# A change to a kernel

A Trainium2 kernel in raw Bass. Each change is traced through the code before it is run; then its result is given, and at the end why.

## The inputs

From the reference program:

~~~python
kernel_name = 'mk_hybrid_d1_jaxref_r8_16f0fa'
~~~

The reference program's inputs, by name, type and shape:

~~~text
L0_attn_a_x: float32 [8, 512, 128]
L0_attn_a_in_proj_w: float32 [512, 128]
L0_attn_a_sel_proj_w: float32 [2072, 128]
L0_attn_a_out_proj_w: float32 [128, 512]
L0_attn_a_A_log: float32 [8]
L0_attn_a_dt_bias: float32 [8]
L0_attn_a_rms_weight: float32 [512]
L0_attn_b_in_proj_w: float32 [384, 128]
L0_attn_b_in_proj_b: float32 [384]
L0_attn_b_out_proj_w: float32 [128, 128]
L0_attn_b_out_proj_b: float32 [128]
L0_ffn_weight: float32 [128, 128]
L0_ffn_alpha: float32 [1]
L0_ffn_bias: float32 [128]
~~~

## The kernel

This version passes the check below. Parts that the changes do not touch are left out, as marked.

~~~python
from contextlib import ExitStack
import numpy as np
import concourse.bass as bass
from concourse import mybir
F32 = mybir.dt.float32
ALU = mybir.AluOpType
ACT = mybir.ActivationFunctionType
AX = mybir.AxisListType
BF16 = mybir.dt.bfloat16
F32R = mybir.dt.float32r
P = 128
NB = 8
NC = 4
NT = NB * NC
H = 8
HH = 4
N = 128
PD = 64
D = 128
UNITS = 2 * NB
AH = 16
AD = D // AH
BIAS_Q, BIAS_KV, BIAS_F, BIAS_O = 0, 4 * D, 8 * D, 12 * D
BIAS = 16 * D
BIAS_IN = 5 * D
SC = 48
COS, SIN, BAND, SW, CD = 0, 8, 16, 32, 40
EPS_LN, EPS_RMS = 1e-5, 1e-6
TERNARY = 0.7
TWO_PI = 2.0 * np.pi
ROUND = 1.5 * 2.0 ** 23
POS = 3
WARM_STATS, WARM_NORM, WARM_SCALARS, WARM_ANGLE, WARM_VALUES, WARM_LAST = 4, 1, 4, 2, 3, 2
USES = [[("T", g), ("F", g), ("T", 2 + g), ("KV", 2 * g), ("KV", 2 * g + 1), ("Q", g),
         ("T", 4 + g), ("O", g), ("T", 6 + g), ("F", 2 + g)] for g in range(2)]
VSTEPS = ["stats0", "var0", "stats1", "var1", "max", "sub", "sum", "rec", "onorm", "stats2", "var2"]
GSTEPS = ["ms", "rr"] + [f"{n}{k}" for k in range(3) for n in ("ve", "nm", "rs", "sh")]
XSTEPS = ["x1", "ffn0", "attn", "ffn1"]
PLACE = {"rr:0": 41, "load:0": 41.01, "x1:0": 43, "var0:0": 44, "rs0:0": 45, "xn0:0": 46, "T0": 47, "F0": 47.01,
         "addF0": 47.02, "load:1": 48, "var1:0": 48.01, "rs1:0": 50, "xn1:0": 50.01, "T2": 51, "KV0": 52,
         "kvout0": 52.01, "rr:1": 52.02, "KV1": 53, "x1:1": 53.01, "kvout1": 54, "var0:1": 54.01, "Q0": 61.02,
         "rs0:1": 56, "xn0:1": 56.01, "T1": 57, "F1": 58, "addF1": 58.01, "var1:1": 59.01, "rs1:1": 60,
         "xn1:1": 61.01, "T3": 62, "KV2": 63, "kvout2": 63.01, "KV3": 64, "kvout3": 64.01, "Q1": 66,
         "prod0": 67.01, "prod1": 67.02, "red0": 68,
         "red1": 69, "prod2": 69.01, "prod3": 70, "red2": 70.01, "red3": 70.02, "prod4": 71, "softmax:0": 71.01,
         "prod5": 72, "red4": 72.01, "exp:0": 72.02, "red5": 73, "prod6": 73.01, "prod7": 73.02, "red6": 74,
         "norms:0": 74.01, "prod8": 74.02, "red7": 74.03, "prod9": 74.04, "softmax:1": 74.05, "red8": 75,
         "exp:1": 75.01, "prod10": 75.02, "red9": 76, "norms:1": 76.01, "red10": 77, "prod11": 77.01, "red11": 78,
         "onorm:0": 78.01, "prod12": 78.02, "T4": 79, "prod13": 79.01, "red12": 79.02, "red13": 80, "prod14": 80.01,
         "prod15": 80.02, "red14": 81, "O0": 81.01, "red15": 81.02, "onorm:1": 82, "addO0": 82.01, "var2:0": 83,
         "T5": 83.01, "rs2:0": 83.02, "xn2:0": 84, "O1": 84.01, "addO1": 85, "T6": 85.01, "var2:1": 86, "F2": 86.01,
         "addF2": 87, "store:0": 88, "rs2:1": 88.01, "xn2:1": 90, "T7": 91, "F3": 92, "addF3": 94, "store:1": 95}
def place(pieces, name, emit):
    pieces.append((PLACE[name], emit))
    pieces.sort(key=lambda piece: piece[0])
def at_pos(pieces, pos, c):
    for at, emit in pieces:
        if int(at) == pos:
            emit(c)
def run_chunks(eng, step, pieces, finish=None):
    for k in range(UNITS):
        step(0, k, pieces, first=True)
    with eng.Fori(1, NC - 1) as c:
        for k in range(UNITS):
            step(c, k, pieces)
    for k in range(UNITS):
        step(NC - 1, k, pieces, last=True)
    if finish:
        finish(NC - 1)
    for pos in range(POS * UNITS, 2 * POS * UNITS):
        at_pos(pieces, pos, NC - 1)
def at_step(pieces, c, k, sub):
    if not (isinstance(c, int) and c == 0):
        at_pos(pieces, POS * (UNITS + k) + sub, c - 1)
    at_pos(pieces, POS * k + sub, c)
def v_step(name, c):
    return len(VSTEPS) * c + VSTEPS.index(name) + 1
def g_step(name, c):
    return len(GSTEPS) * c + GSTEPS.index(name) + 1
def x_step(name, c):
    return len(XSTEPS) * c + XSTEPS.index(name) + 1
def half_of(use):
    return use[1] // 2 if use[0] == "KV" else use[1] % 2
def use_done(use, c):
    uses = USES[half_of(use)]
    return len(uses) * c + uses.index(use) + 1
def has_state(c, k):
    return not (isinstance(c, int) and c == NC - 1 and k >= 0)
def numbered(steps):
    return {name: at + 1 for at, name in enumerate(steps) if name is not None}
PA = numbered(["scal_w"] + [n for c in range(NC + 1) for n in
# ... lines 92 to 95 left out
PV = numbered(["even"] + [n for c in range(NC + 1) for n in
# ... lines 97 to 102 left out
PP = numbered(["scal_w"] + [n for c in range(NC + 1) for n in
# ... lines 104 to 106 left out
def pi_parts():
    c1 = 6.28125
    c2 = float(np.float32(np.round((TWO_PI - c1) * 2.0 ** 21) / 2.0 ** 21))
    return c1, c2, float(np.float32(TWO_PI - c1 - c2))
def hybrid_block(nc, x, in_w, sel_w, out_w, a_log, dt_bias, rms_w, qkv_w, qkv_b, ob_w, ob_b, f_w, f_alpha, f_b, out):
    ctx = ExitStack()
    with ctx:
        def sb(name, shape):
            return ctx.enter_context(nc.sbuf_tensor(name, shape, F32))
        def sem(name):
            return ctx.enter_context(nc.semaphore(name))
        def after(eng, s, count):
            if not isinstance(count, int) or count > 0:
                eng.wait_ge(s, count)
        x_rows = x.rearrange("b (c t) d -> c t b d", c=NC)
        out_rows = out.rearrange("b (c t) d -> c t b d", c=NC)
        alpha_rows = nc.dram_tensor("alpha_rows", [NT * H, P], F32, kind="Internal").ap()
        xT_rows = nc.dram_tensor("xT_rows", [NT, D, P], F32, kind="Internal").ap()
        decay_rows = nc.dram_tensor("decay_rows", [NT * H, P], F32, kind="Internal").ap()
# ... lines 126 to 137 left out
        w_sel_hi = ctx.enter_context(nc.sbuf_tensor("w_sel_hi", [P, 2 * H * N], F32R))
        w_sel_lo = ctx.enter_context(nc.sbuf_tensor("w_sel_lo", [P, 2 * H * N], F32R))
        w_in_hi = ctx.enter_context(nc.sbuf_tensor("w_in_hi", [P, H * PD], F32R))
        w_in_lo = ctx.enter_context(nc.sbuf_tensor("w_in_lo", [P, H * PD], F32R))
# ... lines 142 to 145 left out
        bias3 = ctx.enter_context(nc.sbuf_tensor("bias3", [3, BIAS], BF16))
        ones3 = ctx.enter_context(nc.sbuf_tensor("ones3", [3, P], BF16))
# ... lines 148 to 175 left out
        ks = area[:, 0:1024].rearrange("p (s e) -> p s e", s=NB)
        vals = area[:, 2048:3072].rearrange("p (e r) -> p e r", r=NB)
        xres = area[:, 3072:4096].rearrange("p (s d) -> p s d", s=NB)
        xn = area[:, 4096:5120].rearrange("p (s d) -> p s d", s=NB)
        xnT_f = area[:, 5120:6144].rearrange("p (s d) -> p s d", s=NB)
        prod = area[:, 6144:8192].rearrange("p (k e) -> p k e", k=2)
        att = area[:, 8192:9216]
        att_s = att.rearrange("p (s h r) -> p s h r", s=NB, r=NB)
# ... lines 184 to 193 left out
        def two(name, cols):
            t = sb(name, [P, 2, cols])
            return [t[:, 0], t[:, 1]]
        xt = two("xt", P)
        xt_hi_both = ctx.enter_context(nc.sbuf_tensor("xt_hi", [P, 2, P], F32R))
        xt_lo_both = ctx.enter_context(nc.sbuf_tensor("xt_lo", [P, 2, P], F32R))
        xt_hi, xt_lo = [xt_hi_both[:, k] for k in range(2)], [xt_lo_both[:, k] for k in range(2)]
        sct = two("sct", SC)
        arow = two("arow", H * P)
        drow = two("drow", 4 * P)
        bc, bs, cc_, cs = ([turned[:, 1024 * m + 512 * k:1024 * m + 512 * k + 512] for k in range(2)] for m in range(4))
# ... lines 205 to 219 left out
        ps = ctx.enter_context(nc.psum_tensor("ps", [P, 8, 512], F32))
        BK_B, BK_C, BK_T, BK_G, BK_Y, BK_F0, BK_M, BK_F1 = range(8)
        BK_F = (BK_F0, BK_F1)
# ... lines 223 to 228 left out
        xT_stored, xh_act, xl_dve = sem("xT_stored"), sem("xh_act"), sem("xl_dve")
        packed_done = sem("packed_done")
        xt_in, sct_in = [sem("xt_in0"), sem("xt_in1")], [sem("sct_in0"), sem("sct_in1")]
        arow_in, drow_in = [sem("arow_in0"), sem("arow_in1")], [sem("drow_in0"), sem("drow_in1")]
        b_pe, c_pe, u_pe, tb_pe, tc_pe, g_pe = (sem(n) for n in ("b_pe", "c_pe", "u_pe", "tb_pe", "tc_pe", "g_pe"))
        y_pe, s_pe, o_pe = sem("y_pe"), sem("s_pe"), sem("o_pe")
        bc_dve, l_dve, m_dve, yi_dve, y_dve = (sem(n) for n in ("bc_dve", "l_dve", "m_dve", "yi_dve", "y_dve"))
        s_dve, q_dve, o_dve = (sem(n) for n in ("s_dve", "q_dve", "o_dve"))
        bs_act, c_act, bT_act, cT_act, u_act, ysq_act = (sem(n) for n in ("bs_act", "c_act", "bT_act", "cT_act", "u_act", "ysq_act"))
        band_pool, bn_pool, cn_pool, wu_pool = sem("band_pool"), sem("bn_pool"), sem("cn_pool"), sem("wu_pool")
        f_red, f_prod = sem("f_red"), sem("f_prod")
        fx_in, rows_free, f_pe, f_q, f_T, f_x, f_exp, f_v, f_g, f_n = ([sem(f"{n}{g}") for g in range(2)] for n in (
            "fx_in", "rows_free", "f_pe", "f_q", "f_T", "f_x", "f_exp", "f_v", "f_g", "f_n"))
        block = ctx.enter_context(nc.Block())
        def bank(k):
            return ps[:, k, :]
        def half(g):
            return slice(4 * g, 4 * g + 4)
# ... lines 247 to 249 left out
        def tiles(a):
            return a.rearrange("p (j h) -> p j h", h=H)
        @block.sync
        def _(sp):
# ... lines 254 to 256 left out
            def spread(v, n):
                return v.unsqueeze(0).broadcast_to([P, n])
            smalls = [(dtb[:], spread(dt_bias, H)), (alog[:], spread(a_log, H)),
                      (alpha_c[:], spread(f_alpha, 1))]
            for dst, src in smalls:
                sp.dma_start(dst, src).then_inc(ld_small, 16)
            with nc.allow_non_contiguous_dma("four columns of weights"):
                sp.dma_start(rms_c[:], rms_w.rearrange("(j p) -> p j", p=P)).then_inc(ld_small, 16)
            sp.dma_start(bias_row[:, 0:3 * D], qkv_b.unsqueeze(0)).then_inc(ld_bias, 16)
            sp.dma_start(bias_row[:, 3 * D:4 * D], f_b.unsqueeze(0)).then_inc(ld_bias, 16)
            sp.dma_start(bias_row[:, 4 * D:5 * D], ob_b.unsqueeze(0)).then_inc(ld_bias, 16)
            for j in range(2):
                sp.dma_start(sel_raw[N // 2 * j:N // 2 * (j + 1)],
                             sel_w[0:2 * H * N, :].rearrange("(r p j) d -> j p r d", j=2, p=N // 2)[j]).then_inc(ld_sel, 16)
            for dst, src in [(in_raw, in_w.rearrange("(r p) d -> p r d", p=P)), (out_raw, out_w),
                             (qkv_raw, qkv_w.rearrange("(r p) d -> p r d", p=P)), (ob_raw, ob_w), (f_raw, f_w)]:
                sp.dma_start(dst, src).then_inc(ld_w, 16)
            for c in range(NC):
                sp.wait_ge(pa, PA["T", c, 1])
                sp.dma_start(xT_rows[NB * c:NB * (c + 1)].rearrange("j d t -> d j t"), xnT[:, NB * c:NB * (c + 1), :]).then_inc(xT_stored, 16)
            sp.wait_ge(bias_split, 5)
            for k, part in enumerate(bias_parts):
                for at, src, n in ((BIAS_Q, 0, 1), (BIAS_KV, D, 2), (BIAS_F, 3 * D, 1), (BIAS_O, 4 * D, 1)):
                    sp.dma_start(bias3[k:k + 1, at:at + 4 * D].rearrange("o (r d) -> o r d", d=n * D),
                                 part[:, src:src + n * D].unsqueeze(1).broadcast_to([1, 4 // n, n * D])).then_inc(bias_in, 16)
            sp.wait_ge(pa, PA["rows"])
            for k in range(2):
                sp.dma_start(alpha_rows[P * k:P * (k + 1), :], rows_sb[:, 0, k, :]).then_inc(rows_stored, 16)
                sp.dma_start(decay_rows[P * k:P * (k + 1), :], rows_sb[:, 1, k, :]).then_inc(rows_stored, 16)
            def tile_loads(c, b):
# ... lines 287 to 291 left out
                sp.dma_start(arow[i2], alpha_of_tile[tile].unsqueeze(0)
                             .broadcast_to([P, H * P])).then_inc(arow_in[i2], 16)
                after(sp, y_dve, 2 * (tile - 2) + 2)
                if has_state(c, 2 * (b - 2)):
                    after(sp, s_dve, 2 * (tile - 2) + 2)
                sp.dma_start(sct[i2], packed[:, tile, :]).then_inc(sct_in[i2], 16)
                rows = decay_of_tile[tile]
                for k in range(2):
                    sp.dma_start(drow[i2][64 * k:64 * k + 64].rearrange("p (r t) -> p r t", t=P),
                                 rows[k].unsqueeze(0).broadcast_to([64, 4, P])).then_inc(drow_in[i2], 16)
            sp.wait_ge(pv, PV["packed"])
            sp.wait_ge(pa, PA["packed"])
# ... lines 304 to 312 left out
        def f_alone(use, c):
            name = use[0] + str(use[1])
            return isinstance(c, int) and c == NC - 1 and PLACE[name] >= POS * UNITS
        def f_bank(use, c):
            g = half_of(use)
            if use[0] == "T" or not f_alone(use, c):
                return bank(BK_F[g])
            return bank([(BK_B, BK_C), (BK_G, BK_Y)][g][use[1] % 2 if use[0] == "KV" else 0])
        def q_bank(g):
            return bank(BK_F[g])
        @block.gpsimd
        def _(pool):
            def select(t, src, base, mult, step, op, fill):
                return pool.affine_select(out=t, in_=src, compare_op=op, fill=fill, base=base,
                                          pattern=[[step, P]], channel_multiplier=mult)
# ... lines 328 to 363 left out
            def rotate(dst, by_cos, by_sin):
                out, zc, zs = (a.rearrange("p (h j n) -> p j h n", h=HH, j=2) for a in (dst, by_cos, by_sin))
                pool.tensor_tensor(out[:, 0], zc[:, 0], zs[:, 1], ALU.subtract)
                return pool.tensor_tensor(out[:, 1], zc[:, 1], zs[:, 0], ALU.add)
            def add_b(c, k):
                h, n = k % 2, UNITS * c + k
                pool.wait_ge(bs_act, n + 1)
                after(pool, tb_pe, n - 1)
                if has_state(c, k - 2):
                    after(pool, s_pe, n - 1)
                rotate(bn[h], bc[h], bs[h]).then_inc(bn_pool, 1)
            def band_of(c, k):
                h, i2, n = k % 2, (k // 2) % 2, UNITS * c + k
                pool.wait_ge(sct_in[i2], 16 * (NB // 2 * c + k // 4 + 1))
                after(pool, l_dve, n - 1)
                mask = bandm[:].rearrange("p (a k) -> p a k", k=2).unsqueeze(1).broadcast_to([P, HH, P // 2, 2])
                vals = sct[i2][:, BAND + 2 * HH * h:BAND + 2 * HH * (h + 1)].rearrange("p (h k) -> p h k", k=2)
                pool.tensor_tensor(band[h].rearrange("p (h a k) -> p h a k", h=HH, k=2), mask,
                                  vals.unsqueeze(2).broadcast_to([P, HH, P // 2, 2]), ALU.mult).then_inc(band_pool, 1)
            def add_c(c, k):
                h, n = k % 2, UNITS * c + k
                pool.wait_ge(c_act, n + 1)
                after(pool, tc_pe, n - 1)
                rotate(cn[h], cc_[h], cs[h]).then_inc(cn_pool, 1)
            def weigh_u(c, k):
                h, i2, n = k % 2, (k // 2) % 2, UNITS * c + k
                pool.wait_ge(u_act, NB * c + k // 2 + 1)
                after(pool, s_pe, n - 1)
                w = sct[i2][:, SW + HH * h:SW + HH * h + HH].unsqueeze(2).broadcast_to([P, HH, PD])
                pool.tensor_tensor(wu[h].rearrange("p (h q) -> p h q", q=PD),
                                   u_nat[i2][:, HH * PD * h:HH * PD * (h + 1)].rearrange("p (h q) -> p h q", q=PD),
                                   w, ALU.mult).then_inc(wu_pool, 1)
            def rms_root(c, g):
                rr = rr_f[:, half(g)]
                pool.wait_ge(o_dve, NB * c + 4 * g + 4)
                pool.tensor_tensor(rr, oraw[:, half(g), D], eps_rms[:, half(g)], ALU.add).then_inc(f_g[g], 1)
                pool.wait_ge(f_g[g], g_step("ms", c))
                pool.tensor_tensor(rr, rr, mhalf[:, half(g)], ALU.pow).then_inc(f_g[g], 1)
            def ln_root(c, k, g):
                rs = rs_f[:, half(g)]
                pool.wait_ge(f_v[g], v_step(f"var{k}", c))
                pool.tensor_tensor(rs, mv_f[:, half(g), 1], eps_ln[:, half(g)], ALU.add).then_inc(f_g[g], 1)
                pool.tensor_scalar(sh_f[:, half(g)], mv_f[:, half(g), 0], -1.0, 0.0, ALU.mult, ALU.add).then_inc(f_g[g], 1)
                pool.wait_ge(f_g[g], g_step(f"ve{k}", c))
                pool.tensor_tensor(rs, rs, mhalf[:, half(g)], ALU.pow).then_inc(f_g[g], 1)
                pool.wait_ge(f_g[g], g_step(f"rs{k}", c))
                pool.tensor_tensor(sh_f[:, half(g)], sh_f[:, half(g)], rs, ALU.mult).then_inc(f_g[g], 1)
# ... lines 411 to 443 left out
        def _(act):
            def evac(dst, src):
                return act.activation(dst, src, ACT.Copy)
            count = 0
            def tick(ins, name=None):
                nonlocal count
                count += 1
                ins.then_inc(pa, 1)
                if name is not None:
                    assert PA[name] == count, (name, count)
# ... lines 454 to 500 left out
            def x_high(c, b):
                act.wait_ge(xt_in[b % 2], 16 * (NB // 2 * c + b // 2 + 1))
                after(act, c_pe, 2 * (NB * c + b) - 2)
                evac(xt_hi[b % 2], xt[b % 2]).then_inc(xh_act, 1)
            def u_out(c, k):
                i2, tile = (k // 2) % 2, NB * c + k // 2
                act.wait_ge(u_pe, tile + 1)
                after(act, y_pe, 2 * (tile - 2) + 2)
                if has_state(c, k - 4):
                    after(act, wu_pool, 2 * (tile - 2) + 2)
                evac(u_nat[i2], bank(BK_M)).then_inc(u_act, 1)
            def b_sin(c, k):
                h, i2, n = k % 2, (k // 2) % 2, UNITS * c + k
                act.wait_ge(bc_dve, n + 1)
                act.wait_ge(sct_in[i2], 16 * (NB // 2 * c + k // 4 + 1))
                after(act, bn_pool, n - 1)
                for q in range(HH):
                    last = act.activation(bs[h][:, N * q:N * q + N], bank(BK_B)[:, N * q:N * q + N], ACT.Copy,
                                          scale=sct[i2][:, SIN + HH * h + q:SIN + HH * h + q + 1])
                last.then_inc(bs_act, 1)
            def c_turn(c, k, part):
                h, i2, n = k % 2, (k // 2) % 2, UNITS * c + k
                if part == 0:
                    act.wait_ge(c_pe, n + 1)
                    act.wait_ge(sct_in[i2], 16 * (NB // 2 * c + k // 4 + 1))
                    after(act, cn_pool, n - 1)
                for q in (2 * part, 2 * part + 1):
                    for dst, at in ((cc_, COS), (cs, SIN)):
                        last = act.activation(dst[h][:, N * q:N * q + N], bank(BK_C)[:, N * q:N * q + N], ACT.Copy,
                                              scale=sct[i2][:, at + HH * h + q:at + HH * h + q + 1])
                if part == 1:
                    last.then_inc(c_act, 1)
            def bT_out(c, k):
                h, n = k % 2, UNITS * c + k
                act.wait_ge(tb_pe, n + 1)
                after(act, g_pe, n - 1)
                evac(bT[h], bank(BK_T)).then_inc(bT_act, 1)
            def cT_out(c, k):
                h, n = k % 2, UNITS * c + k
                act.wait_ge(tc_pe, n + 1)
                after(act, y_pe, n - 1)
                evac(cT[h], bank(BK_T)).then_inc(cT_act, 1)
            def y_square(c, b):
                tile = NB * c + b
                act.wait_ge(y_dve, 2 * tile + 2)
                after(act, q_dve, tile)
                act.activation(ysq[:].rearrange("p (t j) -> p j t", j=4), yT[b % 2].rearrange("p (j t) -> p j t", j=4),
                               ACT.Square).then_inc(ysq_act, 1)
            def f_T_out(c, t):
                act.wait_ge(f_pe[t % 2], use_done(("T", t), c))
                evac(xnT_f[:, half(t % 2), :].rearrange("p j t -> p (j t)"), f_bank(("T", t), c)).then_inc(f_T[t % 2], 1)
            def f_kv_out(c, q):
                after(act, f_red, 2 * NB * c)
                act.wait_ge(f_pe[q // 2], use_done(("KV", q), c))
                rows = f_bank(("KV", q), c).rearrange("p (s e) -> p s e", s=2)
                evac(ks[:, 2 * q:2 * q + 2, :], rows[:, :, 0:D])
                evac(vals[:, :, 2 * q:2 * q + 2].rearrange("p e s -> p s e"), rows[:, :, D:2 * D]).then_inc(f_q[q // 2], 1)
            def f_norm(c, k, g):
                act.wait_ge(f_g[g], g_step(f"sh{k}", c))
                for s in range(4 * g, 4 * g + 4):
                    last = act.activation(xn[:, s], xres[:, s], ACT.Identity, bias=sh_f[:, s:s + 1], scale=rs_f[:, s:s + 1])
                last.then_inc(f_n[g], 1)
            def f_softmax_exp(c, g):
                act.wait_ge(f_v[g], v_step("sub", c))
                rows = att[:, 4 * P * g:4 * P * (g + 1)]
                act.activation(q_bank(g), rows, ACT.Exp, scale=float(AD) ** -0.5).then_inc(f_exp[g], 1)
            pieces = []
            for g in range(2):
# ... lines 569 to 574 left out
            def f_load(c, g):
                act.wait_ge(rows_free[g], 16 * c + 16)
                act.dma_start(xres[:, half(g)], x_rows[c][:, half(g)]).then_inc(fx_in[g], 16)
            def f_store(c, g):
                act.wait_ge(f_x[g], x_step("ffn1", c))
                act.dma_start(out_rows[c][:, half(g)], xres[:, half(g)]).then_inc(rows_free[g], 16)
# ... lines 581 to 584 left out
            def step(c, k, pieces, first=False, last=False):
                nxt = not (last and k == UNITS - 1)
                if k % 2 == 0:
                    if not (last and k == UNITS - 2):
                        x_high(c, k // 2 + 1)
                    bT_out(c, k)
                    at_step(pieces, c, k, 0)
                    b_sin(c, k + 1)
                    cT_out(c, k)
                    at_step(pieces, c, k, 1)
                    c_turn(c, k + 1, 0)
                    c_turn(c, k + 1, 1)
                    if not (first and k == 0):
                        y_square(c if k > 1 else c - 1, (k // 2 - 1) % NB)
                    at_step(pieces, c, k, 2)
                else:
                    bT_out(c, k)
                    if nxt:
                        u_out(c, k + 1)
                    at_step(pieces, c, k, 0)
                    if nxt:
                        b_sin(c, k + 1)
                    at_step(pieces, c, k, 1)
                    cT_out(c, k)
                    if nxt:
                        c_turn(c, k + 1, 0)
                        c_turn(c, k + 1, 1)
                    at_step(pieces, c, k, 2)
            def finish(c):
                y_square(c, NB - 1)
            x_high(0, 0)
            b_sin(0, 0)
            c_turn(0, 0, 0)
            c_turn(0, 0, 1)
            u_out(0, 0)
            act.wait_ge(pp, PP["W", 6])
            tick(evac(w_qkv[:], bank(bank_of[6])[:, 0:3 * D]), ("W", 6))
            act.wait_ge(pp, PP["W", 7])
# ... lines 623 to 627 left out
        def _(dve):
            count = 0
            def tick(ins, name=None, wait=False):
                nonlocal count
                count += 1
                ins.then_inc(pv, 1)
                if name is not None:
                    assert PV[name] == count, (name, count)
                if wait:
                    dve.wait_ge(pv, count)
# ... lines 638 to 667 left out
            W = NB * H
# ... lines 669 to 683 left out
            def low_part(g):
                dve.wait_ge(pa, PA["W", g])
                hi, lo = (w_sel_hi[:, 512 * g:512 * g + 512], w_sel_lo[:, 512 * g:512 * g + 512]) if g < 4 else (w_in_hi[:], w_in_lo[:])
                tick(dve.tensor_tensor(lo, bank(bank_of[g]), hi.bitcast(F32), ALU.subtract), ("lo", g))
# ... lines 688 to 716 left out
            tick(dve.tensor_scalar(fsm[:, 1:2], bank(3)[:, NT * H:NT * H + 1], 1.0 / (D * D), TERNARY, ALU.mult, ALU.mult), None, True)
            tick(dve.tensor_scalar(fsm[:, 2:3], fsm[:, 1:2], -1.0, None, ALU.mult))
            low_part(3)
            low_part(4)
            for g in range(2):
                dve.wait_ge(rows_free[g], 16)
            def b_cos(c, k):
                h, i2, n = k % 2, (k // 2) % 2, UNITS * c + k
                dve.wait_ge(b_pe, n + 1)
                dve.wait_ge(sct_in[i2], 16 * (NB // 2 * c + k // 4 + 1))
                after(dve, bn_pool, n - 1)
                cosv = sct[i2][:, COS + HH * h:COS + HH * h + HH].unsqueeze(2).broadcast_to([P, HH, N])
                dve.tensor_tensor(bc[h].rearrange("p (h n) -> p h n", n=N), bank(BK_B).rearrange("p (h n) -> p h n", n=N),
                                  cosv, ALU.mult).then_inc(bc_dve, 1)
            def x_low(c, b):
                dve.wait_ge(xh_act, NB * c + b + 1)
                dve.tensor_tensor(xt_lo[b % 2], xt[b % 2], xt_hi[b % 2].bitcast(F32), ALU.subtract).then_inc(xl_dve, 1)
            def scan(c, k):
                h, i2, n = k % 2, (k // 2) % 2, UNITS * c + k
                dve.wait_ge(arow_in[i2], 16 * (NB // 2 * c + k // 4 + 1))
                dve.wait_ge(band_pool, n + 1)
                after(dve, m_dve, n - 1)
                dve.tensor_tensor_scan(lmat[h], arow[i2][:, HH * P * h:HH * P * (h + 1)], band[h], 0.0,
                                       ALU.mult, ALU.add).then_inc(l_dve, 1)
            def weigh_scores(c, k):
                h, n = k % 2, UNITS * c + k
                dve.wait_ge(g_pe, n + 1)
                dve.wait_ge(l_dve, n + 1)
                after(dve, y_pe, n - 1)
                dve.tensor_tensor(mmat[h], bank(BK_G), lmat[h], ALU.mult).then_inc(m_dve, 1)
            def y_of(c, k, inter):
                h, i2, n = k % 2, (k // 2) % 2, UNITS * c + k
# ... lines 749 to 752 left out
                if inter:
                    dve.wait_ge(drow_in[i2], 32 * (NB // 2 * c + k // 4 + 1))
                    dve.tensor_tensor(yinter[:], bank(BK_Y)[:, 2 * P:4 * P], drow[i2][:, 2 * P * h:2 * P * (h + 1)],
                                      ALU.mult).then_inc(yi_dve, 1)
                    dve.wait_ge(yi_dve, n - UNITS + 2)
                    dve.tensor_tensor(dst, bank(BK_Y)[:, 0:2 * P], yinter[:], ALU.add).then_inc(y_dve, 1)
                else:
                    dve.tensor_copy(dst, bank(BK_Y)[:, 0:2 * P]).then_inc(y_dve, 1)
            def state_of(c, k):
                h, i2, n = k % 2, (k // 2) % 2, UNITS * c + k
                b = k // 2
                st = state[:, b, HH * PD * h:HH * PD * (h + 1)].rearrange("p (h q) -> p h q", q=PD)
                dve.wait_ge(s_pe, n + 1)
                dve.wait_ge(y_pe, n + 1)
                own = bank(BK_G).rearrange("p (h q) -> p h q", q=N)[:, :, 0:PD]
                for q in range(HH):
                    last = dve.scalar_tensor_tensor(st[:, q], st[:, q], sct[i2][:, CD + HH * h + q:CD + HH * h + q + 1], own[:, q],
                                                    ALU.mult, ALU.add)
                last.then_inc(s_dve, 1)
            def y_sum(c, b):
                tile = NB * c + b
                dve.wait_ge(ysq_act, tile + 1)
                after(dve, o_pe, tile)
                dve.tensor_reduce(ysum[:], ysq[:].rearrange("p (t j) -> p t j", j=4), AX.X, ALU.add).then_inc(q_dve, 1)
            def o_out(c, b):
                dve.wait_ge(o_pe, NB * c + b + 1)
                dve.tensor_copy(oraw[:, b, 0:D + 1], bank(BK_M)[:, 0:D + 1]).then_inc(o_dve, 1)
            def f_x1(c, g):
                dve.wait_ge(f_g[g], g_step("rr", c))
                dve.wait_ge(fx_in[g], 16 * c + 16)
                for q in range(4 * g, 4 * g + 4):
                    last = dve.scalar_tensor_tensor(xres[:, q], oraw[:, q, 0:D], rr_f[:, q:q + 1], xres[:, q], ALU.mult, ALU.add)
                last.then_inc(f_x[g], 1)
            def f_var(c, k, g):
                dve.wait_ge(f_x[g], x_step(XSTEPS[k], c))
                for s in range(4 * g, 4 * g + 4):
                    last = dve.bn_stats(stats_f[:, s], xres[:, s])
                last.then_inc(f_v[g], 1)
                dve.wait_ge(f_v[g], v_step(f"stats{k}", c))
                dve.memset(carrier[:], 0.0)
                for s in range(4 * g, 4 * g + 4):
                    last = dve.bn_aggr(mv_f[:, s], stats_f[:, s])
                last.then_inc(f_v[g], 1)
            def f_add(c, what):
                g = what[1] % 2
                dve.wait_ge(f_pe[g], use_done(what, c))
                rows = xres[:, half(g), :].rearrange("p j d -> p (j d)")
                dve.tensor_tensor(rows, f_bank(what, c), rows, ALU.add).then_inc(f_x[g], 1)
            def f_product(c, m):
                if m >= 2:
                    dve.wait_ge(f_red, 2 * NB * c + m - 1)
                if m < NB:
                    for g in range(2):
                        dve.wait_ge(f_q[g], 2 * c + 2)
                    dve.wait_ge(f_pe[m // 4], use_done(("Q", m // 4), c))
                    dve.tensor_tensor(prod[:, m % 2].rearrange("p (r e) -> p r e", r=NB),
                                      q_bank(m // 4)[:, D * (m % 4):D * (m % 4) + D].unsqueeze(1).broadcast_to([P, NB, D]), ks,
                                      ALU.mult).then_inc(f_prod, 1)
                else:
                    g, at = (m - NB) // 4, AH * NB * (m % 4)
                    dve.wait_ge(f_exp[g], c + 1)
                    weights = q_bank(g)[:, at:at + AH * NB].rearrange("p (h r) -> p h r", r=NB)
                    dve.tensor_tensor(prod[:, m % 2].rearrange("p (h d r) -> p h d r", r=NB, d=AD),
                                      weights.unsqueeze(2).broadcast_to([P, AH, AD, NB]),
                                      vals.rearrange("p (h d) r -> p h d r", d=AD), ALU.mult).then_inc(f_prod, 1)
            def f_reduce(c, m):
                dve.wait_ge(f_prod, 2 * NB * c + m + 1)
                if m < NB:
                    dve.tensor_reduce(att_s[:, m].rearrange("p h r -> p r h"),
                                      prod[:, m % 2].rearrange("p (r h d) -> p r h d", r=NB, d=AD),
                                      AX.X, ALU.add).then_inc(f_red, 1)
                else:
                    dve.tensor_reduce(xn[:, m - NB, :], prod[:, m % 2].rearrange("p (e r) -> p e r", r=NB),
                                      AX.X, ALU.add).then_inc(f_red, 1)
            def f_softmax(c, g):
                rows = att_s[:, half(g)]
                dve.wait_ge(f_red, 2 * NB * c + 4 * g + 4)
                dve.tensor_reduce(amax[:, half(g)], rows, AX.X, ALU.max).then_inc(f_v[g], 1)
                dve.wait_ge(f_v[g], v_step("max", c))
                dve.tensor_tensor(rows, rows, amax[:, half(g)].unsqueeze(3).broadcast_to([P, 4, AH, NB]), ALU.subtract).then_inc(f_v[g], 1)
            def f_norms(c, g):
                dve.wait_ge(f_exp[g], c + 1)
                dve.tensor_reduce(asum[:, half(g)], q_bank(g).rearrange("p (s h r) -> p s h r", s=4, r=NB), AX.X, ALU.add).then_inc(f_v[g], 1)
                dve.wait_ge(f_v[g], v_step("sum", c))
                dve.reciprocal(asum[:, half(g)], asum[:, half(g)]).then_inc(f_v[g], 1)
            def f_onorm(c, g):
                dve.wait_ge(f_red, 2 * NB * c + NB + 4 * g + 4)
                dve.wait_ge(f_v[g], v_step("rec", c))
                rows = xn[:, half(g)].rearrange("p s (h d) -> p (s h) d", d=AD)
                dve.tensor_tensor(rows, rows, asum[:, half(g)].rearrange("p s h -> p (s h)").unsqueeze(2).broadcast_to([P, 4 * AH, AD]),
                                  ALU.mult).then_inc(f_v[g], 1)
            pieces = []
            for g in range(2):
# ... lines 846 to 855 left out
                place(pieces, f"red{m}", lambda c, m=m: f_reduce(c, m))
            def step(c, k, pieces, first=False, last=False):
                nxt = not (last and k == UNITS - 1)
                before = not (first and k == 0)
                pc, pk = (c, k - 1) if k else (c - 1, UNITS - 1)
                if k % 2 == 0:
                    b_cos(c, k + 1)
                    at_step(pieces, c, k, 0)
                    if not (last and k == UNITS - 2):
                        x_low(c, k // 2 + 1)
                    if before and has_state(pc, pk):
                        state_of(pc, pk)
                    if before:
                        y_of(pc, pk, not first)
                    at_step(pieces, c, k, 1)
                    scan(c, k + 1)
                    weigh_scores(c, k)
                    at_step(pieces, c, k, 2)
                    if not (first and k == 0):
                        y_sum(c if k > 1 else c - 1, (k // 2 - 1) % NB)
                else:
                    if nxt:
                        b_cos(c, k + 1)
                    at_step(pieces, c, k, 0)
                    if has_state(pc, pk):
                        state_of(pc, pk)
                    at_step(pieces, c, k, 1)
                    if nxt:
                        scan(c, k + 1)
# ... lines 885 to 888 left out
                    at_step(pieces, c, k, 2)
            def finish(c):
                y_of(c, UNITS - 1, True)
                y_sum(c, NB - 1)
                o_out(c, NB - 1)
            x_low(0, 0)
            b_cos(0, 0)
            scan(0, 0)
            dve.wait_ge(pv, PV["lo", 3] - 1)
            tick(dve.tensor_scalar(f_abs, f_raw, fsm[:, 1:2], alpha_c[:, 0:1], ALU.is_gt, ALU.mult))
            tick(dve.tensor_scalar(f_lo, f_raw, fsm[:, 2:3], alpha_c[:, 0:1], ALU.is_lt, ALU.mult), None, True)
            tick(dve.tensor_tensor(f_tern, f_abs, f_lo, ALU.subtract), "tern")
            dve.wait_ge(pp, PP["W", 5])
# ... lines 902 to 906 left out
        def _(pe):
            count = 0
            def tick(ins, name):
                nonlocal count
                count += 1
                ins.then_inc(pp, 1)
                assert PP[name] == count, (name, count)
            def turn(k, src, into=0):
                for q, s in enumerate(src):
                    last = pe.transpose(bank(k)[:, into + P * q:into + P * q + P], s, ident[:])
                return last
            def keep_warm(count, k):
                for _ in range(count):
                    turn(k, [ident[:]] * 4)
# ... lines 921 to 927 left out
            for c in range(NC + 1):
                if c < NC:
                    for g in range(2):
                        pe.wait_ge(pv if g else pa, (PV if g else PA)["xn", c, g])
                        after(pe, pa, PA["T", c - 1, g] if c else 0)
                        tick(turn(1 + g, [xn_pro[c % 2][:, 4 * g + q, :] for q in range(4)]), ("T", c, g))
# ... lines 934 to 946 left out
            def turn_weights(g):
                pe.wait_ge(ld_sel if g < 4 else ld_w, 32 if g < 4 else 80)
                if g >= 2:
                    pe.wait_ge(pv, PV[freed[g]])
                tick(turn(bank_of[g], groups[g]), ("W", g))
# ... lines 952 to 977 left out
            def three_passes(i2, out, hi, lo, signal):
                pe.matmul(out, xt_hi[i2], hi, start=True, stop=False)
                pe.matmul(out, xt_hi[i2], lo, start=False, stop=False)
                pe.matmul(out, xt_lo[i2], hi, start=False, stop=True).then_inc(signal, 1)
            def project_u(c, k):
                tile = NB * c + k // 2
                pe.wait_ge(xl_dve, tile + 1)
                after(pe, u_act, tile)
                after(pe, o_dve, tile - 2)
                three_passes((k // 2) % 2, bank(BK_M), w_in_hi[:], w_in_lo[:], u_pe)
            def project_b(c, k):
                h, i2, n = k % 2, (k // 2) % 2, UNITS * c + k
                pe.wait_ge(xl_dve, NB * c + k // 2 + 1)
                after(pe, bs_act, n)
                at = HH * N * h
                three_passes(i2, bank(BK_B), w_sel_hi[:, at:at + HH * N], w_sel_lo[:, at:at + HH * N], b_pe)
            def project_c(c, k):
                h, i2, n = k % 2, (k // 2) % 2, UNITS * c + k
                pe.wait_ge(xl_dve, NB * c + k // 2 + 1)
                after(pe, c_act, n)
                at = HH * N * (2 + h)
                three_passes(i2, bank(BK_C), w_sel_hi[:, at:at + HH * N], w_sel_lo[:, at:at + HH * N], c_pe)
            def turn_b(c, k):
                h, n = k % 2, UNITS * c + k
                pe.wait_ge(bn_pool, n + 1)
                after(pe, cT_act, n)
                turn(BK_T, [bn[h][:, N * q:N * q + N] for q in range(HH)]).then_inc(tb_pe, 1)
            def turn_c(c, k):
                h, n = k % 2, UNITS * c + k
                pe.wait_ge(cn_pool, n + 1)
                pe.wait_ge(bT_act, n + 1)
                turn(BK_T, [cn[h][:, N * q:N * q + N] for q in range(HH)]).then_inc(tc_pe, 1)
            def scores(c, k):
                h, n = k % 2, UNITS * c + k
                pe.wait_ge(bT_act, n + 1)
                pe.wait_ge(cT_act, n + 1)
                after(pe, m_dve, n)
                if has_state(c, k - 1):
                    after(pe, s_dve, n)
                for q in range(HH):
                    last = pe.matmul(bank(BK_G)[:, P * q:P * q + P], bT[h][:, P * q:P * q + P], cT[h][:, P * q:P * q + P],
                                     start=True, stop=True)
                last.then_inc(g_pe, 1)
            def outputs(c, k, inter):
                h, i2, n = k % 2, (k // 2) % 2, UNITS * c + k
                b, tile = k // 2, NB * c + k // 2
                pe.wait_ge(m_dve, n + 1)
                pe.wait_ge(u_act, tile + 1)
                after(pe, y_dve, n)
# ... lines 1027 to 1037 left out
            def states(c, k):
                h, n = k % 2, UNITS * c + k
                pe.wait_ge(wu_pool, n + 1)
                after(pe, m_dve, n + 1)
                for q in range(HH):
                    at = 2 * P * (q // 2) + 64 * (q % 2)
                    last = pe.matmul(bank(BK_G)[:, at:at + P], bn[h][:, N * q:N * q + N],
                                     wu[h][:, 2 * PD * (q // 2):2 * PD * (q // 2) + 2 * PD], start=True, stop=True)
                last.then_inc(s_pe, 1)
            def project_out(c, b, more):
                tile = NB * c + b
                pe.wait_ge(q_dve, tile + 1)
                pe.wait_ge(u_act, tile + 3 if more else NT)
                for j in range(4):
                    pe.matmul(bank(BK_M)[:, 0:D], yT[b % 2][:, P * j:P * j + P], w_out[:, j], start=(j == 0), stop=(j == 3))
                pe.matmul(bank(BK_M)[:, D:2 * D], ysum[:], ones[:], start=True, stop=True).then_inc(o_pe, 1)
            def f_free(c, use):
                g = half_of(use)
                m = USES[g].index(use)
                if m == 0:
                    return
                what, q = USES[g][m - 1]
                if what == "T":
                    pe.wait_ge(f_T[g], 4 * c + q // 2 + 1)
                elif what == "KV":
                    pe.wait_ge(f_q[g], 2 * c + q % 2 + 1)
                elif what == "Q":
                    pe.wait_ge(f_v[g], v_step("onorm", c))
                else:
                    pe.wait_ge(f_x[g], x_step("attn" if what == "O" else f"ffn{q // 2}", c))
            def f_turn(c, t):
                g, norm = t % 2, ["xn0", "xn1", "onorm", "xn2"][t // 2]
                f_free(c, ("T", t))
                if f_alone(("T", t), c):
                    if norm == "onorm":
                        for m in (7, 9):
                            pe.wait_ge(f_red, 2 * NB * c + m + 4 * g)
                            keep_warm(WARM_VALUES, BK_T)
                    else:
                        for name in ("stats", "var"):
                            pe.wait_ge(f_v[g], v_step(name + norm[2], c))
                            keep_warm(WARM_LAST, BK_T)
                if norm == "onorm":
                    pe.wait_ge(f_v[g], v_step(norm, c))
                else:
                    pe.wait_ge(f_n[g], 3 * c + int(norm[2]) + 1)
                turn(BK_F[g], [xn[:, 4 * g + q, :] for q in range(4)]).then_inc(f_pe[g], 1)
            def f_project(c, use):
                what, g = use[0], use[1] % 2
# ... lines 1087 to 1094 left out
                for q in range(4):
                    last = pe.matmul(f_bank(use, c)[:, P * q:P * q + P], xnT_f[:, 4 * g + q, :], w, start=False, stop=(q == 3))
                last.then_inc(f_pe[g], 1)
            def f_kv(c, q):
                f_free(c, ("KV", q))
                pe.matmul(f_bank(("KV", q), c), ones3[:], bias3[:, BIAS_KV:BIAS_KV + 4 * D], start=True, stop=False)
                for r in range(2):
                    last = pe.matmul(f_bank(("KV", q), c)[:, 2 * D * r:2 * D * r + 2 * D], xnT_f[:, 2 * q + r, :], w_qkv[:, D:3 * D],
                                     start=False, stop=(r == 1))
                last.then_inc(f_pe[q // 2], 1)
            def f_query(c, g):
                f_free(c, ("Q", g))
                pe.matmul(q_bank(g), ones3[:], bias3[:, BIAS_Q:BIAS_Q + 4 * D], start=True, stop=False)
                for r in range(4):
                    last = pe.matmul(q_bank(g)[:, D * r:D * r + D], xnT_f[:, 4 * g + r, :], w_qkv[:, 0:D], start=False, stop=(r == 3))
                last.then_inc(f_pe[g], 1)
            pieces = []
            for what, q in USES[0] + USES[1]:
# ... lines 1113 to 1154 left out
            def finish(c):
                outputs(c, UNITS - 1, True)
                project_out(c, NB - 1, False)
# ... lines 1158 to 1166 left out
_INS = ["L0_attn_a_x", "L0_attn_a_in_proj_w", "L0_attn_a_sel_proj_w", "L0_attn_a_out_proj_w", "L0_attn_a_A_log",
        "L0_attn_a_dt_bias", "L0_attn_a_rms_weight", "L0_attn_b_in_proj_w", "L0_attn_b_in_proj_b",
        "L0_attn_b_out_proj_w", "L0_attn_b_out_proj_b", "L0_ffn_weight", "L0_ffn_alpha", "L0_ffn_bias"]
def kernel(**inputs):
# ... lines 1171 to 1174 left out
    for name in _INS:
        a = np.ascontiguousarray(inputs[name])
        arrays[f"in_{name}_dram"] = a
        args.append(nc.dram_tensor(f"in_{name}_dram", a.shape, mybir.dt.from_np(a.dtype), kind="ExternalInput").ap())
    args.append(nc.dram_tensor("out_dram", arrays["in_L0_attn_a_x_dram"].shape, F32, kind="ExternalOutput").ap())
# ... lines 1180 to 1183 left out
~~~

## The check

Each version is built for the chip and then run in the instruction-level simulator with its race detector on. The run must end, and the outputs must be finite and agree with the reference within bounds. A version can fail by a data race, a semaphore race, a deadlock, NaN or inf, wrong values, a read of memory that it has not written, or a refusal by the build. The simulator fills memory that was never written with NaN and refuses most reads of bytes that still belong to an earlier tile. The race detector takes semaphore waits and drains, with what follows from them, as order. Queue order serves between TensorE's matmuls and transposes, except in the row-tile case below; on another engine it does not order a compute instruction's write after an earlier compute instruction's read, whatever the distance. It also counts as data races, when nothing orders them, two engines on one PSUM bank and 32-partition quadrant, reads included; two matmuls from different row tiles of one tiling mode into one bank and quadrant; and two Pool instructions in which different Q7 cores both read or both write the same 16 partitions, the cores being counted from each operand's start partition. A wait on an engine's compute instruction covers its earlier compute instructions. Most reads of SBUF or PSUM bytes last written under another tensor's name are refused, padding included.

## Change 1, to the kernel above

~~~diff
--- before.py
+++ after.py
@@ -232,7 +232,7 @@
         arow_in, drow_in = [sem("arow_in0"), sem("arow_in1")], [sem("drow_in0"), sem("drow_in1")]
         b_pe, c_pe, u_pe, tb_pe, tc_pe, g_pe = (sem(n) for n in ("b_pe", "c_pe", "u_pe", "tb_pe", "tc_pe", "g_pe"))
         y_pe, s_pe, o_pe = sem("y_pe"), sem("s_pe"), sem("o_pe")
-        bc_dve, l_dve, m_dve, yi_dve, y_dve = (sem(n) for n in ("bc_dve", "l_dve", "m_dve", "yi_dve", "y_dve"))
+        l_dve, m_dve, yi_dve, y_dve = (sem(n) for n in ("l_dve", "m_dve", "yi_dve", "y_dve"))
         s_dve, q_dve, o_dve = (sem(n) for n in ("s_dve", "q_dve", "o_dve"))
         bs_act, c_act, bT_act, cT_act, u_act, ysq_act = (sem(n) for n in ("bs_act", "c_act", "bT_act", "cT_act", "u_act", "ysq_act"))
         band_pool, bn_pool, cn_pool, wu_pool = sem("band_pool"), sem("bn_pool"), sem("cn_pool"), sem("wu_pool")
@@ -509,15 +509,18 @@
                 if has_state(c, k - 4):
                     after(act, wu_pool, 2 * (tile - 2) + 2)
                 evac(u_nat[i2], bank(BK_M)).then_inc(u_act, 1)
-            def b_sin(c, k):
+            def b_turn(c, k, part):
                 h, i2, n = k % 2, (k // 2) % 2, UNITS * c + k
-                act.wait_ge(bc_dve, n + 1)
-                act.wait_ge(sct_in[i2], 16 * (NB // 2 * c + k // 4 + 1))
-                after(act, bn_pool, n - 1)
-                for q in range(HH):
-                    last = act.activation(bs[h][:, N * q:N * q + N], bank(BK_B)[:, N * q:N * q + N], ACT.Copy,
-                                          scale=sct[i2][:, SIN + HH * h + q:SIN + HH * h + q + 1])
-                last.then_inc(bs_act, 1)
+                if part == 0:
+                    act.wait_ge(b_pe, n + 1)
+                    act.wait_ge(sct_in[i2], 16 * (NB // 2 * c + k // 4 + 1))
+                    after(act, bn_pool, n - 1)
+                for q in (2 * part, 2 * part + 1):
+                    for dst, at in ((bc, COS), (bs, SIN)):
+                        last = act.activation(dst[h][:, N * q:N * q + N], bank(BK_B)[:, N * q:N * q + N], ACT.Copy,
+                                              scale=sct[i2][:, at + HH * h + q:at + HH * h + q + 1])
+                if part == 1:
+                    last.then_inc(bs_act, 1)
             def c_turn(c, k, part):
                 h, i2, n = k % 2, (k // 2) % 2, UNITS * c + k
                 if part == 0:
@@ -589,7 +592,8 @@
                         x_high(c, k // 2 + 1)
                     bT_out(c, k)
                     at_step(pieces, c, k, 0)
-                    b_sin(c, k + 1)
+                    b_turn(c, k + 1, 0)
+                    b_turn(c, k + 1, 1)
                     cT_out(c, k)
                     at_step(pieces, c, k, 1)
                     c_turn(c, k + 1, 0)
@@ -603,7 +607,8 @@
                         u_out(c, k + 1)
                     at_step(pieces, c, k, 0)
                     if nxt:
-                        b_sin(c, k + 1)
+                        b_turn(c, k + 1, 0)
+                        b_turn(c, k + 1, 1)
                     at_step(pieces, c, k, 1)
                     cT_out(c, k)
                     if nxt:
@@ -613,7 +618,8 @@
             def finish(c):
                 y_square(c, NB - 1)
             x_high(0, 0)
-            b_sin(0, 0)
+            b_turn(0, 0, 0)
+            b_turn(0, 0, 1)
             c_turn(0, 0, 0)
             c_turn(0, 0, 1)
             u_out(0, 0)
@@ -720,14 +726,6 @@
             low_part(4)
             for g in range(2):
                 dve.wait_ge(rows_free[g], 16)
-            def b_cos(c, k):
-                h, i2, n = k % 2, (k // 2) % 2, UNITS * c + k
-                dve.wait_ge(b_pe, n + 1)
-                dve.wait_ge(sct_in[i2], 16 * (NB // 2 * c + k // 4 + 1))
-                after(dve, bn_pool, n - 1)
-                cosv = sct[i2][:, COS + HH * h:COS + HH * h + HH].unsqueeze(2).broadcast_to([P, HH, N])
-                dve.tensor_tensor(bc[h].rearrange("p (h n) -> p h n", n=N), bank(BK_B).rearrange("p (h n) -> p h n", n=N),
-                                  cosv, ALU.mult).then_inc(bc_dve, 1)
             def x_low(c, b):
                 dve.wait_ge(xh_act, NB * c + b + 1)
                 dve.tensor_tensor(xt_lo[b % 2], xt[b % 2], xt_hi[b % 2].bitcast(F32), ALU.subtract).then_inc(xl_dve, 1)
@@ -799,34 +797,35 @@
                 rows = xres[:, half(g), :].rearrange("p j d -> p (j d)")
                 dve.tensor_tensor(rows, f_bank(what, c), rows, ALU.add).then_inc(f_x[g], 1)
             def f_product(c, m):
+                g, q = m // NB, m % 4
                 if m >= 2:
                     dve.wait_ge(f_red, 2 * NB * c + m - 1)
-                if m < NB:
-                    for g in range(2):
-                        dve.wait_ge(f_q[g], 2 * c + 2)
-                    dve.wait_ge(f_pe[m // 4], use_done(("Q", m // 4), c))
+                if m % NB < 4:
+                    for part in range(2):
+                        dve.wait_ge(f_q[part], 2 * c + 2)
+                    dve.wait_ge(f_pe[g], use_done(("Q", g), c))
                     dve.tensor_tensor(prod[:, m % 2].rearrange("p (r e) -> p r e", r=NB),
-                                      q_bank(m // 4)[:, D * (m % 4):D * (m % 4) + D].unsqueeze(1).broadcast_to([P, NB, D]), ks,
+                                      q_bank(g)[:, D * q:D * q + D].unsqueeze(1).broadcast_to([P, NB, D]), ks,
                                       ALU.mult).then_inc(f_prod, 1)
                 else:
-                    g, at = (m - NB) // 4, AH * NB * (m % 4)
                     dve.wait_ge(f_exp[g], c + 1)
-                    weights = q_bank(g)[:, at:at + AH * NB].rearrange("p (h r) -> p h r", r=NB)
+                    weights = q_bank(g)[:, AH * NB * q:AH * NB * (q + 1)].rearrange("p (h r) -> p h r", r=NB)
                     dve.tensor_tensor(prod[:, m % 2].rearrange("p (h d r) -> p h d r", r=NB, d=AD),
                                       weights.unsqueeze(2).broadcast_to([P, AH, AD, NB]),
                                       vals.rearrange("p (h d) r -> p h d r", d=AD), ALU.mult).then_inc(f_prod, 1)
             def f_reduce(c, m):
+                s = 4 * (m // NB) + m % 4
                 dve.wait_ge(f_prod, 2 * NB * c + m + 1)
-                if m < NB:
-                    dve.tensor_reduce(att_s[:, m].rearrange("p h r -> p r h"),
+                if m % NB < 4:
+                    dve.tensor_reduce(att_s[:, s].rearrange("p h r -> p r h"),
                                       prod[:, m % 2].rearrange("p (r h d) -> p r h d", r=NB, d=AD),
                                       AX.X, ALU.add).then_inc(f_red, 1)
                 else:
-                    dve.tensor_reduce(xn[:, m - NB, :], prod[:, m % 2].rearrange("p (e r) -> p e r", r=NB),
+                    dve.tensor_reduce(xn[:, s, :], prod[:, m % 2].rearrange("p (e r) -> p e r", r=NB),
                                       AX.X, ALU.add).then_inc(f_red, 1)
             def f_softmax(c, g):
                 rows = att_s[:, half(g)]
-                dve.wait_ge(f_red, 2 * NB * c + 4 * g + 4)
+                dve.wait_ge(f_red, 2 * NB * c + NB * g + 4)
                 dve.tensor_reduce(amax[:, half(g)], rows, AX.X, ALU.max).then_inc(f_v[g], 1)
                 dve.wait_ge(f_v[g], v_step("max", c))
                 dve.tensor_tensor(rows, rows, amax[:, half(g)].unsqueeze(3).broadcast_to([P, 4, AH, NB]), ALU.subtract).then_inc(f_v[g], 1)
@@ -836,7 +835,7 @@
                 dve.wait_ge(f_v[g], v_step("sum", c))
                 dve.reciprocal(asum[:, half(g)], asum[:, half(g)]).then_inc(f_v[g], 1)
             def f_onorm(c, g):
-                dve.wait_ge(f_red, 2 * NB * c + NB + 4 * g + 4)
+                dve.wait_ge(f_red, 2 * NB * c + NB * g + NB)
                 dve.wait_ge(f_v[g], v_step("rec", c))
                 rows = xn[:, half(g)].rearrange("p s (h d) -> p (s h) d", d=AD)
                 dve.tensor_tensor(rows, rows, asum[:, half(g)].rearrange("p s h -> p (s h)").unsqueeze(2).broadcast_to([P, 4 * AH, AD]),
@@ -859,7 +858,6 @@
                 before = not (first and k == 0)
                 pc, pk = (c, k - 1) if k else (c - 1, UNITS - 1)
                 if k % 2 == 0:
-                    b_cos(c, k + 1)
                     at_step(pieces, c, k, 0)
                     if not (last and k == UNITS - 2):
                         x_low(c, k // 2 + 1)
@@ -874,8 +872,6 @@
                     if not (first and k == 0):
                         y_sum(c if k > 1 else c - 1, (k // 2 - 1) % NB)
                 else:
-                    if nxt:
-                        b_cos(c, k + 1)
                     at_step(pieces, c, k, 0)
                     if has_state(pc, pk):
                         state_of(pc, pk)
@@ -892,7 +888,6 @@
                 y_sum(c, NB - 1)
                 o_out(c, NB - 1)
             x_low(0, 0)
-            b_cos(0, 0)
             scan(0, 0)
             dve.wait_ge(pv, PV["lo", 3] - 1)
             tick(dve.tensor_scalar(f_abs, f_raw, fsm[:, 1:2], alpha_c[:, 0:1], ALU.is_gt, ALU.mult))
@@ -1070,8 +1065,8 @@
                 f_free(c, ("T", t))
                 if f_alone(("T", t), c):
                     if norm == "onorm":
-                        for m in (7, 9):
-                            pe.wait_ge(f_red, 2 * NB * c + m + 4 * g)
+                        for m in (5, 7):
+                            pe.wait_ge(f_red, 2 * NB * c + m + NB * g)
                             keep_warm(WARM_VALUES, BK_T)
                     else:
                         for name in ("stats", "var"):
~~~

### Trace

1. The diff in order.
   - Semaphores: `bc_dve` is dropped.
   - ACT: `b_sin` becomes `b_turn(c, k, part)`. It writes `bc[h]` and `bs[h]` from `bank(BK_B)`, and only part 1 increments `bs_act`.
   - ACT `step`, odd and even branches, and ACT prologue: two `b_turn` calls replace each `b_sin`.
   - DVE: `b_cos` is deleted.
   - DVE `f_product`: m now runs scores of half 0 (0-3), values of half 0 (4-7), scores of half 1 (8-11), values of half 1 (12-15).
   - `f_reduce`: same order, targets `att_s[:, s]` or `xn[:, s, :]`.
   - `f_softmax` and `f_onorm`: new `f_red` counts.
   - DVE `step` and prologue: the `b_cos` calls are gone.
   - PE `f_turn`: m in (5, 7) with `NB * g`. `PLACE` is not in the diff.

2. Operands of `b_turn`. PSUM is read by ScalarE in fp32, with SBUF output and a [P,1] SBUF scale, the same form as `c_turn`. `COS + HH*h + q` spans 0..7 and `SIN + ...` spans 8..15, so both match the sct layout. `bc` views are 512 wide in `turned`, and four writes of 128 fill them. The values equal the old product with `cosv`.

3. Waits removed with `b_cos`: `b_pe`, `sct_in`, `bn_pool` on DVE, and `bc_dve` on ACT. Is `bc` still ordered? `b_turn` part 0 waits `b_pe >= n+1`, `sct_in` and `bn_pool >= n-1`. The Pool reader `add_b` waits `bs_act >= n+1`, whose increment sits on the last ACT activation, and a wait on it covers the earlier ones. `project_b` waits `bs_act >= n` before rewriting bank B. Write-after-read on `bc[h]`: for n=2, Pool's `add_b` number 0 must be done, which is `bn_pool >= 1`. That matches.

4. Did ACT depend on `bc_dve` to know that DVE's prologue had ended before it touched `turned`? For n=0, `b_pe >= 1` comes from `project_b`, which waits `xl_dve >= 1`, which `x_low(0, 0)` increments. `x_low` stands after the printed `rows_free` waits of the DVE prologue, as `b_cos(0, 0)` did, so the order remains through `xl_dve`.

5. Did DVE depend on the lost `sct_in` wait in `state_of`, which reads `sct[i2][:, CD...]`? It waits `s_pe >= n+1`; `states` waits `wu_pool >= n+1`; Pool's `band_of` waits `sct_in` for the tile. Where Pool's own step places it is not printed, but `y_pe` is also waited: `outputs` waits `m_dve`, `weigh_scores` waits `g_pe`, `scores` waits `bT_act` and `cT_act`, and those follow ACT's `sct_in` waits via `bn_pool` and `bs_act`. Covered for every k.
   Reload of sct: the SP wait on `y_dve >= 2*(tile-2)+2` sits behind `m_dve`, `g_pe`, `bT_act`, `tb_pe`, `bn_pool`, `bs_act`. So the new ACT cosine reads are included.

6. Could the ACT move form a cycle? `b_turn(c, k+1)` needs `b_pe`, which needs `xl_dve` and `bs_act >= n`, both from earlier work. On an even k, `x_high` for the next tile comes before it on ACT. The old code needed the same `b_pe` through `b_cos`. No new edge closes a loop here.

7. Counts in the attention pieces. Scores of half 0 finish at `f_red = 16c+4`; `f_softmax(c,0)` waits `16c+4`. Half 1 finishes after m=11: 16c+12 = 16c + 8*1 + 4. `f_onorm`: 16c+8 and 16c+16, right. `f_turn` waits 16c+5+8g and 16c+7+8g, within reach. Slots s: m=4..7 give s=0..3, m=8..11 give 4..7, m=12..15 give 4..7. Indices are right.

8. Does the emission order on DVE suit the new meaning of m? The pieces are emitted by `PLACE`, sorted in `place`, and `at_pos` emits those whose integer part equals the position. DVE is one in-order queue. From `PLACE`: red3 at 70.02, prod4 at 71, softmax:0 at 71.01, prod5 at 72, red4 at 72.01, exp:0 at 72.02 on ACT. Position 71 is 3*(16+7)+2, so for c=0 it is met in `step` at chunk 1, k=7, sub 2.

9. Run it for c=0. prod0..prod3 and red0..red3 bring `f_red` to 4. Then prod4: `g, q = 4 // 8, 4 % 4` = 0, 0. The wait `f_red >= 3` passes. `m % NB < 4` is 4 < 4, false, so the else branch runs `dve.wait_ge(f_exp[0], 1)`.

10. Who raises `f_exp[0]`? Only `f_softmax_exp(c, 0)`, after `act.wait_ge(f_v[0], v_step("sub", 0))`, which is 6. `f_v[0]` reaches 4 with stats0, var0, stats1, var1 (var1:0 at 48.01). Steps 5 ("max") and 6 ("sub") are incremented only in `f_softmax(0, 0)`, placed at 71.01. That is behind prod4 in the same DVE queue, at the same integer position and after it in the sort. DVE therefore waits for ACT, and ACT waits for an instruction behind DVE's blocked wait.

11. Might an unprinted line place the products differently? The diff leaves the DVE placement lines as they were, and the printed one is `place(pieces, f"red{m}", lambda c, m=m: f_reduce(c, m))`. `place` reads `PLACE[name]`, and the prod names appear only there. Before the change prod4 was a score product for half 1, needing `f_pe[1]` and `f_q`, so position 71 was fine; the first value product, prod8, was at 74.02, after exp:0. That agrees with the table having been made for the old numbering. The `has_state` and Fori forms do not alter this: chunk 1 is inside the loop, and its first trip already blocks.

12. Would a race appear earlier? Up to position 71 the only changed accesses are the `b_turn` ones, closed in steps 3 to 5, and score products of half 0, which do as before. Half 1's score placement comes later and is never reached. `f_exp` has no other printed source, and no increment can make it 1.

13. Weighing: the one certain fault is the cycle prod4 -> `f_exp[0]` -> `f_v[0]` "sub" -> `f_softmax` behind prod4, independent of timing. The likely outcome is that DVE stops in the first loop trip at k=7, with the other engines stopping behind it.

Verdict before the run: it deadlocks (chance of passing: 4 in 100).

### Result

The version deadlocked.

~~~text
DeadlockException: Deadlock detected!
simulate(): machine quiescent with 8 timeline(s) still parked — deadlock:
  Core 0: ACT waits for DVE, DVE waits for ACT.
  The program has branches, so an instruction said to be still to come may never run.
  Core 0: ACT is stuck at I-2560 (Activation, kernel.py:569): f_v0 (Sem171) is 4 and must be >= 6. DVE I-4111 (BNStats, kernel.py:787) adds 1 on each pass of its loop, and DVE is stuck in that loop at I-4478; 30 more instructions would add to it.
  Core 0: DVE is stuck at I-4478 (TensorTensor, kernel.py:813): f_exp0 (Sem169) is 0 and must be >= 1. ACT I-2560 (Activation, kernel.py:569) would add 1, but ACT is stuck at it; 2 more instructions would add to it.
  Core 0: PE is stuck at I-7201 (EventSemaphore, just before kernel.py:1013): cT_act (Sem148) is 24 and must be >= 25. ACT I-2183 (Activation, kernel.py:446) adds 1 on each pass of its loop, and ACT is stuck in that loop at I-2560; 31 more instructions would add to it.
  Core 0: PL is stuck at I-1052 (EventSemaphore, just before kernel.py:366): bs_act (Sem145) is 25 and must be >= 26. ACT I-2180 (Activation, kernel.py:520) adds 1 on each pass of its loop, and ACT is stuck in that loop at I-2560; 30 more instructions would add to it.
  Core 0: SP is stuck at I-358 (EventSemaphore, just before kernel.py:297): y_dve (Sem141) is 23 and must be >= 24. DVE I-4153 (TensorTensor, kernel.py:756) adds 1 on each pass of its loop,
~~~

## Trying a fix

Steps 8 to 11 already found this fault. DVE I-4478 is `prod4`, parked on `f_exp0` 0 of 1. ACT I-2560 is `exp:0`, parked on `f_v0` 4 of 6, the "sub" of `softmax:0` behind `prod4`. `softmax:1` would block next, ahead of `red8` to `red11`. The repair must renew `PLACE`.

~~~diff
--- before.py
+++ after.py
@@ -43,10 +43,11 @@
          "xn1:1": 61.01, "T3": 62, "KV2": 63, "kvout2": 63.01, "KV3": 64, "kvout3": 64.01, "Q1": 66,
          "prod0": 67.01, "prod1": 67.02, "red0": 68,
-         "red1": 69, "prod2": 69.01, "prod3": 70, "red2": 70.01, "red3": 70.02, "prod4": 71, "softmax:0": 71.01,
-         "prod5": 72, "red4": 72.01, "exp:0": 72.02, "red5": 73, "prod6": 73.01, "prod7": 73.02, "red6": 74,
-         "norms:0": 74.01, "prod8": 74.02, "red7": 74.03, "prod9": 74.04, "softmax:1": 74.05, "red8": 75,
-         "exp:1": 75.01, "prod10": 75.02, "red9": 76, "norms:1": 76.01, "red10": 77, "prod11": 77.01, "red11": 78,
-         "onorm:0": 78.01, "prod12": 78.02, "T4": 79, "prod13": 79.01, "red12": 79.02, "red13": 80, "prod14": 80.01,
-         "prod15": 80.02, "red14": 81, "O0": 81.01, "red15": 81.02, "onorm:1": 82, "addO0": 82.01, "var2:0": 83,
+         "red1": 69, "prod2": 69.01, "prod3": 70, "red2": 70.01, "red3": 70.02, "softmax:0": 71.01,
+         "exp:0": 72.02, "prod4": 74, "norms:0": 74.01, "prod5": 74.02, "red4": 74.03,
+         "prod6": 75, "red5": 75.01, "prod7": 75.02, "red6": 76, "prod8": 76.01, "red7": 76.02, "prod9": 76.03,
+         "red8": 77, "prod10": 77.01, "red9": 77.02, "prod11": 77.03, "red10": 77.04, "red11": 77.05,
+         "softmax:1": 77.06, "exp:1": 78, "onorm:0": 78.01, "T4": 79, "prod12": 80, "norms:1": 80.01,
+         "prod13": 80.02, "red12": 80.03, "prod14": 81, "O0": 81.01, "red13": 81.02, "prod15": 81.03,
+         "red14": 81.04, "red15": 81.05, "onorm:1": 82, "addO0": 82.01, "var2:0": 83,
          "T5": 83.01, "rs2:0": 83.02, "xn2:0": 84, "O1": 84.01, "addO1": 85, "T6": 85.01, "var2:1": 86, "F2": 86.01,
          "addF2": 87, "store:0": 88, "rs2:1": 88.01, "xn2:1": 90, "T7": 91, "F3": 92, "addF3": 94, "store:1": 95}
~~~

Every product follows the reduction two before it, each softmax follows its four score reductions, and value products follow their exponential by two positions, as `norms:0` did. `onorm:0`, `onorm:1`, `T4` and `O0` stay, so PE's waits keep their sources. `f_v` order is unchanged. The risk is a cycle through left-out step lines, or a race in the `b_turn` rewrite that only the last chunk would show; both look unlikely. Chance of passing: 87 in 100.

The patched version passed the check.

The run confirms that the new table cures the deadlock and that every chunk, the last one included, gives no race and no wrong value; the patched version was not run on a chip. The order of the products is kept. Between `softmax:0` and `prod4` DVE has no attention piece left to overlap with `exp:0`, and between `exp:1` and `prod12` only `onorm:0`. The part that moves `softmax:1` was not tested alone.

## Why change 1 failed

The rule comes from the code and the message: nothing behind a blocked wait in an in-order queue can satisfy it, directly or through another engine. The Trainium skill's PSUM page states that VectorE and ScalarE queues are strict FIFO, so a chip would hang as well (not run). Before the change the first value product was `prod8` at 74.02, behind `softmax:0` and `exp:0`. The table suited that numbering and does not suit the new one.

The trace in hindsight. The forecast was right. Step 10 decided it, on steps 8 and 9, which hold. Position 71 = 3*(16+7)+2 recounts correctly, and the printed `y_dve` of 23 and `cT_act` of 24 fit DVE at k=7 and ACT at k=8. Steps 8 and 11 assume that the left-out placement lines use `prod{m}` with `PLACE`; the message and the passing run bear that out. Step 5 leans on the partly left-out `outputs`. Step 12 did not look at `softmax:1`, a further block in the old table. The first result left steps 3 to 6 on `b_turn` open beyond the stop. The patched version passed with those lines unchanged, so their conclusion holds for the whole run in the check.

To carry over. When a change renumbers or reorders pieces in an in-order queue, walk the emitted order again, under the new numbering where a separate table sets it. Check that nothing a wait needs, directly or through another engine, stands behind that wait in its own queue.
